# A change to a kernel

A Trainium2 kernel in raw Bass. Each change is traced through the code before it is run; then its result is given, and at the end why.

## The inputs

The reference program's inputs, by name, type and shape:

~~~text
L0_attn_hidden_states: float32 [4, 1024, 128]
L0_attn_w_q: float32 [1024, 128]
L0_attn_w_k: float32 [256, 128]
L0_attn_w_v: float32 [256, 128]
L0_attn_w_o: float32 [128, 1024]
L0_attn_w_kgen: float32 [3, 128]
L0_attn_b_kgen: float32 [3]
L0_attn_w_conv: float32 [128, 1, 3]
L0_attn_b_conv: float32 [128]
L0_ffn_Wr: float32 [128, 8]
L0_ffn_br: float32 [8]
L0_ffn_W1: float32 [8, 128, 512]
L0_ffn_b1: float32 [8, 512]
L0_ffn_W2: float32 [8, 512, 128]
L0_ffn_b2: float32 [8, 128]
L1_attn_Wqkv: float32 [1536, 128]
L1_attn_Wo: float32 [128, 512]
L1_ffn_router_w: float32 [128, 16]
L1_ffn_router_b: float32 [16]
L1_ffn_w1: float32 [16, 128, 256]
L1_ffn_b1: float32 [16, 256]
L1_ffn_w2: float32 [16, 256, 128]
L1_ffn_b2: float32 [16, 128]
~~~

## The kernel

This version passes the check below. Parts that the changes do not touch are left out, as marked.

~~~python
from contextlib import ExitStack
import numpy as np
import concourse.bass as bass
from concourse import mybir
F32, BF16, F16, U32 = (mybir.dt.float32, mybir.dt.bfloat16, mybir.dt.float16, mybir.dt.uint32)
ALU = mybir.AluOpType
ACT = mybir.ActivationFunctionType
AX = mybir.AxisListType.X
# ... lines 9 to 14 stand in the diff
                 pos_t, out):
    B, S, C = x_in.shape
    D = 64
    NH = w_q.shape[0] // D
    NKV = w_k.shape[0] // D
    REP = NH // NKV
    T = S // P
    NT = B * T
    HALF = T // 2
    NCH = S // D
    OC = 2 * (D + 1)
    NS = 18
    E0, F0 = wr0.shape[1], w1_0.shape[2]
    E1, F1 = wr1.shape[1], w1_1.shape[2]
    NH1 = w_o1.shape[1] // D
# ... lines 30 to 34 left out
    for name, w in names:
        col[name] = n
        n += w.shape[0] * w.shape[1] // C
    WCOLS = n
    ctx = ExitStack()
    with ctx:
# ... lines 41 to 44 left out
        ps = ctx.enter_context(nc.psum_tensor("ps", [P, 8, BANK], F32))
        x_sb = sb("x_sb", [P, NT, C])
        xnt = sb("xnt", [P, B, S + 2])
# ... lines 48 to 50 left out
        hcur = sb("hcur", [P, S])
        g_cur = sb("g_cur", [P, T, C])
        kst = sb("kst", [P, NKV, S], F16)
        kst2 = sb("kst2", [P, NKV, S], F16)
        vbd = sb("vbd", [P, NKV, T, OC])
        qhi = [sb(f"qhi{i}", [P, S], F16) for i in range(2)]
# ... lines 57 to 59 left out
        weighted_sb = [sb(f"weighted{i}", [P, NCH, D]) for i in range(2)]
# ... lines 61 to 103 left out
        share = sb("share", [P, NT, E1])
        carry = sb("carry", [P, NT, E1])
        top8 = sb("top8", [P, NT, 8])
        acc = sb("acc", [P, 4, C])
        def named(*names):
            return [sem(name) for name in names]
# ... lines 110 to 112 left out
        ident_ready, pool_step, consts_ready, spread_ready, zeros_ready = named(
            "ident_ready", "pool_step", "consts_ready", "spread_ready", "zeros_ready")
        w_psum, w_copied = named("w_psum", "w_copied")
        dve_step, centered, squared, var_ready, std_ready, normed, xt_psum, xt_copied = named(
            "dve_step", "centered", "squared", "var_ready", "std_ready", "normed", "xt_psum", "xt_copied")
# ... lines 118 to 124 left out
        s_psum, s_max, mhi_ready, m_ready, mt_psum, mt_ready = named(
            "s_psum", "s_max", "mhi_ready", "m_ready", "mt_psum", "mt_ready")
        st_psum, e_ready, pv_psum, inv_ready, sumw_ready, coef_ready, weighted_a, weighted_b, weighted = named(
            "st_psum", "e_ready", "pv_psum", "inv_ready", "sumw_ready", "coef_ready", "weighted_a",
            "weighted_b", "weighted")
        tree_step, chunks_summed, total_ready = named("tree_step", "chunks_summed", "total_ready")
        tinv_ready, att_normed, at_psum, at_ready, y_psum, prod_ready, x_ready = named(
            "tinv_ready", "att_normed", "at_psum", "at_ready", "y_psum", "prod_ready", "x_ready")
        logits_psum, shifted, r_exp, share_ready, st_psum1, e_ready1 = named(
# ... lines 134 to 139 stand in the diff
        h1_ready, v1_psum, v1_ready, w1_ready, qk_psum, qkf_ready, qk_hi, qk_ready = named(
            "h1_ready", "v1_psum", "v1_ready", "w1_ready", "qk_psum", "qkf_ready", "qk_hi", "qk_ready")
        s1_psum, s1_max, mhi1_ready, m1_ready, mt1_psum, mt1_ready, pv1_psum, inv1_ready, att1_ready = named(
            "s1_psum", "s1_max", "mhi1_ready", "m1_ready", "mt1_psum", "mt1_ready", "pv1_psum", "inv1_ready",
            "att1_ready")
        at1_psum, at1_ready, y1_psum, prod1_ready, x1_ready = named(
            "at1_psum", "at1_ready", "y1_psum", "prod1_ready", "x1_ready")
        flat1 = big1[:].rearrange("p a b c -> p (a b c)")
        flat2 = big2[:].rearrange("p a b -> p (a b)")
        up_w = flat1[:, 0:E1 * F1].rearrange("p (e f) -> p e f", e=E1)
# ... lines 150 to 156 stand in the diff
        v1 = vbd[:].rearrange("p k t c -> p (k t c)").rearrange("p (h t c) -> p h t c", h=NH1, t=T)
        NU = HALF + T
        LATE = [range(0, 0), range(0, 3), range(3, 6), range(6, 8)]
        EARLY1 = [range(0, 0), range(0, 1), range(1, 2), range(2, 4)]
# ... lines 161 to 164 left out
        xn = big1[:].rearrange("p a b c -> p (a b c)")[:, 0:NT * C].rearrange("p (t c) -> p t c", c=C)
        sq = big1[:].rearrange("p a b c -> p (a b c)")[:, NT * C:2 * NT * C].rearrange("p (t c) -> p t c", c=C)
        wraw = big2[:].rearrange("p a b -> p (a b)")[:, 0:WCOLS]
        hmid = big2[:].rearrange("p a b -> p (a b)")[:, 0:F0 // P * S].rearrange("p (f t) -> p f t", f=F0 // P)
        MROWS = slice(D, D + 32)
        mt_ps = ps[:, 7, :].bitcast(F16)[:, 0:P]
        o_ps = ps[:, 4:7, 0:3 * OC].rearrange("p a (b c) -> p a b c", c=D + 1)
        s_ps = ps[:, 0:2, :].rearrange("p a b -> p (a b)")
        W1B = S // BANK
# ... lines 174 to 180 left out
        def chain(signal, ins, eng, tally):
            tally[0] += 1
            ins.then_inc(signal, 1)
            eng.wait_ge(signal, tally[0])
# ... lines 185 to 206 left out
        def _(sp):
# ... lines 208 to 210 left out
            for name, w in names:
                dst = wraw[:, col[name]:col[name] + w.shape[0] * w.shape[1] // C]
# ... lines 213 to 215 left out
                else:
                    sp.dma_start(dst, w).then_inc(weights_loaded, 16)
# ... lines 218 to 225 left out
            sp.dma_start(br1_sb[:], br1.rearrange("(a e) -> a e", a=1).to_broadcast([P, E1])).then_inc(pos_loaded, 16)
# ... lines 227 to 239 left out
            sp.wait_ge(x_ready, B * T)
            sp.dma_start(pos2[0:D, :], pos_t).then_inc(pos_loaded, 16)
            sp.dma_start(pos2[D:P, :], pos_t).then_inc(pos_loaded, 16)
            sp.wait_ge(xt_psum, 2 * B * W1B)
            sp.dma_start(up_w, w1_1.rearrange("e c f -> c e f")).then_inc(experts_loaded, 16)
            for f in range(F1 // P):
                sp.dma_start(down_w[:, :, f, :], w2_1[:, f * P:(f + 1) * P, :].rearrange("e p c -> p e c")).then_inc(experts_loaded, 16)
# ... lines 247 to 252 left out
        def _(pool):
            step = [0]
# ... lines 255 to 275 left out
            pool.nop().then_inc(chunks_summed, 2)
            pool.wait_ge(w_copied, WCOLS // BANK)
# ... lines 278 to 282 left out
            def stage_wq(H, g, j, p):
                pool.nop(nofuse=True)
                src = wt[:, bass.ds(col["q"] + g * REP * D + j * D, D)]
                nc.gpsimd.tensor_copy(wq_dup[p][:, 0:D], src)
                nc.gpsimd.tensor_copy(wq_dup[p][:, D:P], src).then_inc(wq_ready, 1)
            def sequence(b, more):
                pool.wait_ge(q_psum, START + b * NH * W1B)
                stage_wq(b * NH, 0, 0, 0)
                stage_wq(b * NH + 1, 0, 1, 1)
                def head(H, g, j, left):
                    if left >= 2:
                        pool.wait_ge(q_psum, START + (H + 1) * W1B)
                        stage_wq(H + 2, g, j + 2, j % 2)
                    for t in range(T):
                        n = H * T + t
                        w = weighted_sb[t % 2]
                        pool.wait_ge(weighted, START + n + 1)
# ... lines 300 to 303 left out
                        nc.gpsimd.tensor_tensor(w[:, 0:2, :], w[:, 0:2, :], w[:, 2:4, :], ALU.add).then_inc(tree_step, 1)
                        pool.wait_ge(tree_step, n * 3 + 3)
                        nc.gpsimd.tensor_tensor(big2[:, t, bass.ds(g * REP * D + j * D, D)], w[:, 0, :], w[:, 1, :],
# ... lines 307 to 313 stand in the diff
                def stage_qk(H, h, p):
                    pool.nop(nofuse=True)
                    for i, dst in enumerate((wq_dup[p][:], wk_dup[:, p, :])):
                        src = wt[:, bass.ds(col["qkv"] + h * 3 * D + i * D, D)]
                        nc.gpsimd.tensor_copy(dst[:, 0:D], src)
                        last = nc.gpsimd.tensor_copy(dst[:, D:P], src)
                    last.then_inc(w1_ready, 1)
                pool.wait_ge(qk_psum, START + b * NH1 * NP)
                stage_qk(b * NH1, 0, 0)
                stage_qk(b * NH1 + 1, 1, 1)
# ... lines 324 to 329 left out
        def _(act):
            for started in (g_ready, mt_ready, mt1_ready):
                act.nop().then_inc(started, START)
            def norm_act(L):
# ... lines 334 to 341 left out
                for u in range(B * W1B):
                    act.wait_ge(xt_psum, L * B * W1B + u + 1)
                    nc.scalar.copy(xnt[:, u // W1B, bass.ds(1 + u % W1B * BANK, BANK)], ps[:, u % 2, :]).then_inc(xt_copied, 1)
            norm_act(0)
            for u in range(WCOLS // BANK):
                act.wait_ge(w_psum, u + 1)
                nc.scalar.copy(wt[:, u * BANK:(u + 1) * BANK], ps[:, 2 + u % 2, :]).then_inc(w_copied, 1)
# ... lines 349 to 352 left out
            def copy_keys(b, kv):
# ... lines 354 to 356 left out
                nc.scalar.copy(kst2[0:D, kv, :], k_ps[0:D]).then_inc(k_hi, 1)
# ... lines 358 to 367 left out
            def sequence(b, more):
                def q_leading(H, p, i, bank):
                    act.wait_ge(q_psum, START + H * W1B + i + 1)
                    nc.scalar.mul(qhi[p][:, i * BANK:(i + 1) * BANK], ps[:, bank, :], SCALE).then_inc(q_hi, 1)
# ... lines 372 to 391 left out
                def take_values(g):
                    for t in (0, HALF):
                        nc.scalar.copy(vcur[:, t:t + HALF, :], vbd[:, g, t:t + HALF, :]).then_inc(vcur_ready, 1)
# ... lines 395 to 403 left out
                act.wait_ge(prod_ready, START + b * T)
                for t in range(T):
                    act.wait_ge(f2_psum, b * T + t + 1)
                    nc.scalar.activation(g_cur[:, t, :], ps[:, 2 + t % 2, 0:C], ACT.Silu).then_inc(g_ready, 1)
                max_rows(b * NH, 0, 0)
                exps(b * NH, 0, range(8))
                def head(H, g, j, left):
                    p = j % 2
                    max_rows(H, p, 1)
                    for t in range(T):
# ... lines 414 to 417 left out
                        elif left >= 1:
# ... lines 419 to 421 left out
                        if t >= HALF and left == 0 and more:
# ... lines 423 to 428 left out
                for t in range(T):
                    act.wait_ge(at_psum, b * T + t + 1)
                    a_ps = ps[:, 2 * (t % 2):2 * (t % 2) + 2, :].rearrange("p a b -> p (a b)")
                    if t >= 2:
                        act.wait_ge(y_psum, b * T + t - 1)
# ... lines 434 to 441 stand in the diff
                    act.wait_ge(b2_psum, u - 1)
                nc.scalar.copy(att_t[u % 2][0:E1, 0:4, :].rearrange("p a b -> p (a b)"), ps[0:E1, u % 2, :]).then_inc(ct_ready, 1)
                act.wait_ge(b2_psum, u + 1)
# ... lines 445 to 456 stand in the diff
                    act.wait_ge(v1_psum, b * T + t + 1)
                    nc.scalar.copy(v1[:, :, t, 0:D], ps[:, 4 + t % 2, :].rearrange("p (h d) -> p h d", d=D)).then_inc(v1_ready, 1)
                def leading(H, p, i):
                    which, half = PARTS[i]
                    cols = slice(half * BANK, (half + 1) * BANK)
                    act.wait_ge(qkf_ready, START + H * NP + i + 1)
                    if which == 0:
                        nc.scalar.mul(qhi[p][:, cols], qkf[0][:, cols], SCALE).then_inc(qk_hi, 1)
                    else:
                        nc.scalar.copy(kst[:, p, cols], qkf[1][:, cols])
                        nc.scalar.copy(kst2[0:D, p, cols], qkf[1][0:D, cols]).then_inc(qk_hi, 1)
                def max_rows1(H, p, half):
                    act.wait_ge(mt1_psum, START + H * 2 + half + 1)
                    for t in range(HALF):
                        c0 = half * BANK + t * P
                        last = nc.scalar.copy(q2[p][MROWS, c0:c0 + P], mt_ps[32 * t:32 * t + 32, :])
                    last.then_inc(mt1_ready, 1)
                def exps1(H, units, tiles_done=None):
                    for half, blk in units:
# ... lines 476 to 480 left out
                        nc.scalar.activation(big1[:, half, blk, c0:BANK], ps[:, 2 + blk % 2, c0:BANK],
                                             ACT.Exp).then_inc(e_ready1, 1)
                for p in range(2):
                    for i in range(NP):
                        leading(b * NH1 + p, p, i)
                max_rows1(b * NH1, 0, 0)
                exps1(b * NH1, UNITS[0])
                def head1(H, h, p, left):
                    max_rows1(H, p, 1)
                    for t in range(T):
                        if t < HALF:
                            exps1(H, [UNITS[1][i] for i in LATE[t]], H * T)
                        elif left >= 1:
# ... lines 494 to 496 left out
                        if t >= HALF and left >= 2:
                            leading(H + 2, p, t - HALF)
                each_head1(act, b, head1)
                for t in range(T):
                    act.wait_ge(at1_psum, b * T + t + 1)
                    if t >= 2:
                        act.wait_ge(y1_psum, b * T + t - 1)
                    nc.scalar.copy(att_t[t % 2][:, 0:4, :].rearrange("p a b -> p (a b)"), ps[:, t % 2, :]).then_inc(at1_ready, 1)
# ... lines 505 to 513 stand in the diff
            dve.wait_ge(ident_ready, 1)
            do(nc.vector.tensor_copy(ident_h[:], ident[:]))
            do(nc.vector.tensor_reduce(row_chunk[:], ident[:].rearrange("p (s c) -> p c s", c=16), AX, ALU.add))
            nc.vector.tensor_copy(ident_f16[:], ident[:])
            dve.wait_ge(zeros_ready, 1)
            for kv in range(NKV):
                last = nc.vector.tensor_copy(kst2[MROWS, kv, :].rearrange("p (c k) -> p c k", k=D),
# ... lines 521 to 524 left out
            def norm_dve(L):
                bs = lambda b: slice(b * T, (b + 1) * T)
                for b in range(B):
# ... lines 528 to 530 left out
                    do(nc.vector.tensor_scalar(stat[:, 1, bs(b)], stat[:, 0, bs(b)], 1.0 / C, None, ALU.mult))
                    nc.vector.tensor_tensor(xn[:, bs(b), :], x_sb[:, bs(b), :], wide(stat[:, 1, bs(b)], C),
                                            ALU.subtract).then_inc(centered, 1)
                for b in range(B):
                    dve.wait_ge(squared, L * B + b + 1)
                    do(nc.vector.tensor_reduce(stat[:, 0, bs(b)], sq[:, bs(b), :], AX, ALU.add))
                    nc.vector.tensor_scalar(stat[:, 2, bs(b)], stat[:, 0, bs(b)], 1.0 / C, EPS, ALU.mult,
# ... lines 538 to 545 left out
            for b in range(B):
                dve.wait_ge(xt_copied, W1B * (b + 1))
                do(nc.vector.tensor_reduce(stat[:, 1, b:b + 1], xnt[:, b, 1:S + 1], AX, ALU.add))
            nc.vector.tensor_scalar(ctx_mean[:], stat[:, 1, 0:B], 1.0 / S, None, ALU.mult).then_inc(ctx_ready, 1)
# ... lines 550 to 562 left out
            def convolve(b, k):
# ... lines 564 to 567 left out
                else:
                    dve.wait_ge(conv_step, b * 2 + k)
                    first = 0 if k == 1 else 2
# ... lines 571 to 573 left out
            def keys_rest(b, kv):
                dve.wait_ge(k_hi, b * NKV + kv + 1)
                k_ps = ps[:, 2 * (kv % 2):2 * (kv % 2) + 2, :].rearrange("p a b -> p (a b)")
                nc.vector.tensor_tensor(kst[D:P, kv, :], k_ps[D:P], kst[D:P, kv, :], ALU.subtract).then_inc(k_ready, 1)
# ... lines 578 to 581 left out
            def sequence(b, more):
                def q_rest(H, p, i, bank):
                    cols = slice(i * BANK, (i + 1) * BANK)
                    dve.wait_ge(q_hi, H * W1B + i + 1)
                    nc.vector.scalar_tensor_tensor(out=q2[p][0:D, cols], in0=ps[0:D, bank, :], scalar=SCALE,
                                                   in1=qhi[p][0:D, cols], op0=ALU.mult,
                                                   op1=ALU.subtract).then_inc(q_ready, 1)
                def maxima(H, t, bank=0):
                    dve.wait_ge(s_psum, H * T + t + 1)
                    if t % HALF == 0:
                        dve.wait_ge(m_ready, START + H * 2 + t // HALF)
# ... lines 593 to 595 left out
                    if t % HALF == HALF - 1:
# ... lines 597 to 602 left out
                        nc.vector.tensor_tensor(mhl[:, :, 16:32], negm[:], mhl[:, :, 0:16], ALU.subtract).then_inc(m_ready, 1)
# ... lines 604 to 608 left out
                def head(H, g, j, left):
                    for t in range(T):
# ... lines 611 to 621 left out
                        nc.vector.tensor_tensor(w[:, 12:16, :], o_ps[:, 2, 0:4, 0:D], wide(coef[:, 12:16], D),
                                                ALU.mult).then_inc(weighted_a, 1)
                        nc.vector.tensor_tensor(w[:, 0:6, :], o_ps[:, 0, :, 0:D], wide(coef[:, 0:6], D),
                                                ALU.mult).then_inc(weighted_b, 1)
                        nc.vector.tensor_tensor(w[:, 6:12, :], o_ps[:, 1, :, 0:D], wide(coef[:, 6:12], D),
                                                ALU.mult).then_inc(weighted, 1)
# ... lines 628 to 631 left out
                        if left == 0 and more:
                            if t == 0:
                                dve.wait_ge(q_psum, START + (H + 1) * W1B)
# ... lines 635 to 638 left out
                    nc.vector.tensor_reduce(total[:, bass.ds(g * REP + j, 1), :].rearrange("p a t -> p (a t)"),
# ... lines 640 to 651 left out
                for t in range(T):
                    dve.wait_ge(y_psum, b * T + t + 1)
                    nc.vector.tensor_tensor(prod[t % 2][:], ps[:, 4 + t % 2, 0:C], g_cur[:, t, :], ALU.mult).then_inc(prod_ready, 1)
                    dve.wait_ge(prod_ready, START + b * T + t + 1)
                    xt = x_sb[:, bass.ds(b * T + t, 1), :].rearrange("p a c -> p (a c)")
                    nc.vector.tensor_tensor(xt, xt, prod[t % 2][:], ALU.add).then_inc(x_ready, 1)
            each_sequence(dve, sequence)
# ... lines 659 to 664 stand in the diff
            rb = br1_sb[:].unsqueeze(1).to_broadcast([P, NT, E1])
            row = stat[:, 0, :]
            do(nc.vector.tensor_tensor(rt[0], logits, rb, ALU.add))
            do(nc.vector.tensor_reduce(row, rt[0], AX, ALU.max))
            nc.vector.tensor_tensor(rt[0], rt[0], wide(row, E1), ALU.subtract).then_inc(shifted, 1)
# ... lines 670 to 672 left out
            do(nc.vector.tensor_tensor(rt[2], rt[1], wide(stat[:, 2, :], E1), ALU.mult))
            for t in range(NT):
                last = nc.vector.max(top8[:, t, :], rt[2][:, t, :])
            do(last)
            fourth = top8[:, :, 3:4].to_broadcast([P, NT, E1])
# ... lines 678 to 683 left out
            do(nc.vector.tensor_tensor(rt[5], rt[5], wide(stat[:, 3, :], E1), ALU.add))
            do(nc.vector.tensor_scalar(rt[6], rt[5], 4.0, None, ALU.is_le))
            do(nc.vector.tensor_tensor(rt[4], rt[4], rt[6], ALU.mult))
            do(nc.vector.tensor_tensor(rt[3], rt[3], rt[4], ALU.add))
            do(nc.vector.tensor_tensor(rt[2], rt[2], rt[3], ALU.mult))
# ... lines 689 to 710 stand in the diff
                    which, half = PARTS[i]
                    cols = slice(half * BANK, (half + 1) * BANK)
                    dve.wait_ge(qk_psum, START + H * NP + i + 1)
                    dve.wait_ge(qk_ready, NP + H * NP + i - NP + 1)
                    nc.vector.tensor_tensor(qkf[which][:, cols], ps[:, 6, :], pos2[:, cols],
                                            ALU.add).then_inc(qkf_ready, 1)
                def rest(H, p, i):
                    which, half = PARTS[i]
                    cols = slice(half * BANK, (half + 1) * BANK)
                    dve.wait_ge(qk_hi, H * NP + i + 1)
                    if which == 0:
                        nc.vector.scalar_tensor_tensor(out=q2[p][0:D, cols], in0=qkf[0][0:D, cols], scalar=SCALE,
                                                       in1=qhi[p][0:D, cols], op0=ALU.mult,
                                                       op1=ALU.subtract).then_inc(qk_ready, 1)
                    else:
                        nc.vector.tensor_tensor(kst[D:P, p, cols], qkf[1][D:P, cols], kst[D:P, p, cols],
                                                ALU.subtract).then_inc(qk_ready, 1)
                def maxima1(H, t):
                    dve.wait_ge(s1_psum, H * T + t + 1)
                    if t % HALF == 0:
                        dve.wait_ge(m1_ready, START + H * 2 + t // HALF)
                    nc.vector.tensor_reduce(negm1[:, t % HALF, :], s_ps[:, 0:(t + 1) * P], AX, ALU.max,
                                            negate=True).then_inc(s1_max, 1)
                    if t % HALF == HALF - 1:
# ... lines 735 to 740 left out
                        nc.vector.tensor_tensor(mhl[:, :, 16:17], negm1[:], mhl[:, :, 0:1],
                                                ALU.subtract).then_inc(m1_ready, 1)
# ... lines 743 to 747 left out
                for t in range(T):
                    maxima1(b * NH1, t)
                    if t < NP:
                        add_positions(b * NH1 + 1, t)
                    if 1 <= t <= NP:
                        rest(b * NH1 + 1, 1, t - 1)
                def head1(H, h, p, left):
                    for t in range(T):
# ... lines 756 to 763 left out
                        nc.vector.tensor_scalar(att1[:, t, bass.ds(h * D, D)], ps[:, 4 + t % 2, 0:D], zinv1[:, t:t + 1],
                                                None, ALU.mult).then_inc(att1_ready, 1)
# ... lines 766 to 770 left out
                for t in range(T):
                    dve.wait_ge(y1_psum, b * T + t + 1)
                    gt = gate1[:, bass.ds(b * T + t, 1), :].rearrange("p a c -> p (a c)")
                    nc.vector.tensor_tensor(prod[t % 2][:], ps[:, 4 + t % 2, 0:C], gt, ALU.mult).then_inc(prod1_ready, 1)
                    dve.wait_ge(prod1_ready, b * T + t + 1)
                    xt = x_sb[:, bass.ds(b * T + t, 1), :].rearrange("p a c -> p (a c)")
# ... lines 777 to 782 stand in the diff
                for u in range(B * W1B):
                    pe.wait_ge(normed, L * B + u // W1B + 1)
                    if u >= 2:
                        pe.wait_ge(xt_copied, L * B * W1B + u - 1)
# ... lines 787 to 792 left out
            for u in range(WCOLS // BANK):
# ... lines 794 to 811 left out
            pe.wait_ge(xt_copied, B * W1B)
            pe.wait_ge(w_copied, WCOLS // BANK)
# ... lines 814 to 835 left out
            def sequence(b, more):
# ... lines 837 to 862 left out
                def turn_maxima(H, half):
                    pe.wait_ge(m_ready, START + H * 2 + half + 1)
                    pe.wait_ge(mt_ready, START + H * 2 + half)
                    nc.tensor.transpose(mt_ps, mhl[:].rearrange("p a b -> p (a b)"), ident_f16[:]).then_inc(mt_psum, 1)
                def turned_scores(H, g, p, half, units, first=False):
                    for blk in units:
# ... lines 869 to 873 left out
                        dst = ps[:, 2 + blk % 2, :]
# ... lines 875 to 883 left out
                pe.wait_ge(prod_ready, START + b * T)
                hidden(range(4))
                for i in range(W1B):
                    pe.wait_ge(q_ready, b * NH * W1B + i + 1)
                    queries(b * NH + 1, 1, i, i)
                hidden(range(4, 8))
                pe.wait_ge(q_ready, (b * NH + 2) * W1B)
# ... lines 891 to 905 left out
                def head(H, g, j, left):
                    p = j % 2
                    g_next, p_next = (g, 1 - p) if j < REP - 1 else (g + 1, 1 - p)
                    for t in range(T):
                        n = H * T + t
                        for blk in range(T):
                            if blk == 0:
                                pe.wait_ge(weighted_a, START + n)
                            if blk == 2:
                                pe.wait_ge(weighted_b, START + n)
                            if blk == 5:
                                pe.wait_ge(weighted, START + n)
# ... lines 918 to 921 left out
                            bank, place = product_place(blk)
# ... lines 923 to 961 left out
                for t in range(T):
                    if t + 1 < T:
                        turn_output(t + 1)
                    if t >= 2:
                        pe.wait_ge(prod_ready, START + b * T + t - 1)
                    pe.wait_ge(at_ready, b * T + t + 1)
                    for f in range(8):
                        last = nc.tensor.matmul(ps[:, 4 + t % 2, 0:C], att_t[t % 2][:, f, :],
# ... lines 970 to 974 left out
            pe.wait_ge(xt_copied, 2 * B * W1B)
            pe.wait_ge(pos_loaded, 16 * 7)
            tile = lambda n: xnt[:, n // T, 1 + n % T * P:1 + (n % T + 1) * P]
            for n in range(NT):
                last = nc.tensor.matmul(ps[:, 6, n * E1:(n + 1) * E1], tile(n), wr1_sb[:], start=True, stop=True)
            last.then_inc(logits_psum, 1)
            pe.wait_ge(share_ready, 1)
            def turn_shares(u):
                if u >= 2:
                    pe.wait_ge(ct_ready, u - 1)
                for i in range(4):
                    last = nc.tensor.transpose(ps[0:E1, u % 2, i * P:(i + 1) * P], share[:, 4 * u + i, :], ident[:])
                last.then_inc(ct_psum, 1)
            turn_shares(0)
            for u in range(NT // 4):
                if u + 1 < NT // 4:
                    turn_shares(u + 1)
                pe.wait_ge(ct_ready, u + 1)
                if u >= 2:
                    pe.wait_ge(b2_ready, u - 1)
                for i in range(4):
                    last = nc.tensor.matmul(ps[:, 2 + u % 2, i * P:(i + 1) * P], att_t[u % 2][0:E1, i, :], b2_sb[:],
# ... lines 997 to 1032 stand in the diff
                    if t >= 2:
                        pe.wait_ge(v1_ready, b * T + t - 1)
                    wv = wt[:, col["qkv"]:col["qkv"] + NH1 * 3 * D].rearrange("p (h d) -> p h d", h=NH1)
                    nc.tensor.matmul(ps[:, 4 + t % 2, :], hcur[:, t * P:(t + 1) * P], wv[:, :, 2 * D:3 * D],
                                     start=True, stop=True).then_inc(v1_psum, 1)
                def project(H, p, i):
# ... lines 1039 to 1041 left out
                    pe.wait_ge(qkf_ready, START + H * NP + i)
                    nc.tensor.matmul(ps[:, 6, :], wq_dup[p][:] if which == 0 else wk_dup[:, p, :],
                                     hcur[:, half * BANK:(half + 1) * BANK], start=True, stop=True).then_inc(qk_psum, 1)
                def scores1(H, p, t, wait):
                    if wait:
                        pe.wait_ge(s1_max, H * T + t)
                    last_bank = t * P // BANK
                    for c in range(last_bank + 1):
                        n = min(BANK, (t + 1) * P - c * BANK)
                        last = nc.tensor.matmul(ps[:, c, 0:n], qhi[p][:, t * P:(t + 1) * P],
                                                kst[:, p, c * BANK:c * BANK + n], start=True, stop=(c < last_bank))
                    d = t * P % BANK
                    nc.tensor.matmul(ps[:, last_bank, d:d + P], ident_h[:], mask_qk[:], start=False,
                                     stop=True).then_inc(s1_psum, 1)
                def turn_maxima1(H, half):
                    pe.wait_ge(m1_ready, START + H * 2 + half + 1)
                    pe.wait_ge(mt1_ready, START + H * 2 + half)
                    nc.tensor.transpose(mt_ps, mhl[:].rearrange("p a b -> p (a b)"), ident_f16[:]).then_inc(mt1_psum, 1)
                def turned_scores1(H, p, units, first=False):
                    for half, blk in units:
# ... lines 1062 to 1065 left out
                        if not (first and blk < 2):
                            pe.wait_ge(e_ready1, u - 1)
                        dst = ps[:, 2 + blk % 2, c0:BANK]
                        kb = kst[:, p, blk * P:(blk + 1) * P]
                        q0 = half * BANK + c0
                        nc.tensor.matmul(dst, kb, qhi[p][:, q0:(half + 1) * BANK], start=True, stop=False)
                        last = nc.tensor.matmul(dst, kst2[:, p, blk * P:(blk + 1) * P], q2[p][:, q0:(half + 1) * BANK],
# ... lines 1073 to 1078 left out
                for i in range(NP):
                    project(b * NH1, 0, i)
                for t in range(T):
                    if t % HALF == 0:
                        pe.wait_ge(qk_ready, NP + b * NH1 * NP + (2 if t == 0 else NP))
                    scores1(b * NH1, 0, t, t > 0)
                    if t < NP:
                        project(b * NH1 + 1, 1, t)
                    if t == HALF - 1:
                        turn_maxima1(b * NH1, 0)
                    if t >= HALF:
                        turned_scores1(b * NH1, 0, UNITS[0][t - HALF:t - HALF + 1], first=True)
                def head1(H, h, p, left):
# ... lines 1092 to 1098 stand in the diff
                            if t % HALF != 0 and blk == t:
                                pe.wait_ge(e_ready1, H * NU + unit_index(half, blk) + 1)
                            last = nc.tensor.matmul(ps[:, 4 + t % 2, 0:D + 1],
                                                    big1[:, half, blk, bass.ds(t % HALF * P, P)],
                                                    v1[:, bass.ds(h, 1), blk, :].rearrange("p a c -> p (a c)"),
# ... lines 1104 to 1118 left out
                        elif left >= 1:
                            turned_scores1(H + 1, 1 - p, [UNITS[0][i] for i in EARLY1[t - HALF]])
                        if 1 <= t < NP and left >= 2:
                            project(H + 2, p, t)
# ... lines 1123 to 1129 stand in the diff
                        last = nc.tensor.transpose(ps[:, t % 2, f * P:(f + 1) * P], att1[:, t, f * P:(f + 1) * P], ident[:])
                    last.then_inc(at1_psum, 1)
                turn_output1(0)
                for t in range(T):
# ... lines 1134 to 1138 left out
                    for f in range(4):
                        last = nc.tensor.matmul(ps[:, 4 + t % 2, 0:C], att_t[t % 2][:, f, :],
# ... lines 1141 to 1166 left out
~~~

## The check

Each version is built for the chip and then run in the instruction-level simulator with its race detector on. The run must end, and the outputs must be finite and agree with the reference within bounds. A version can fail by a data race, a semaphore race, a deadlock, NaN or inf, wrong values, a read of memory that it has not written, or a refusal by the build. The simulator fills memory that was never written with NaN and refuses most reads of bytes that still belong to an earlier tile.

## Change 1, to the kernel above

~~~diff
--- before.py
+++ after.py
@@ -9,6 +9,7 @@
 P = 128
 BANK = 512
 START = 1
+PLACES = 2
 EPS = 1e-5
 def gated_layers(nc, x_in, w_q, w_k, w_v, w_o, w_kgen, b_kgen, w_conv, b_conv,
                  wr0, br0, w1_0, b1_0, w2_0, b2_0, w_qkv, w_o1, wr1, br1, w1_1, b1_1, w2_1, b2_1,
@@ -134,6 +135,8 @@
             "logits_psum", "shifted", "r_exp", "share_ready", "st_psum1", "e_ready1")
         ct_psum, ct_ready, b2_psum, b2_ready, experts_loaded = named(
             "ct_psum", "ct_ready", "b2_psum", "b2_ready", "experts_loaded")
+        x_hi_ready, x_lo_ready, w_hi_ready, w_lo_ready, mid_hi_ready, mid_lo_ready = named(
+            "x_hi_ready", "x_lo_ready", "w_hi_ready", "w_lo_ready", "mid_hi_ready", "mid_lo_ready")
         up_psum, up_ready, down_psum, acc_ready, gate1_ready, pos_loaded, ones_ready, masks_ready = named(
             "up_psum", "up_ready", "down_psum", "acc_ready", "gate1_ready", "pos_loaded", "ones_ready",
             "masks_ready")
@@ -150,7 +153,23 @@
         down_w = flat1[:, E1 * F1:2 * E1 * F1].rearrange("p (e f c) -> p e f c", e=E1, f=F1 // P)
         gate1 = flat2[:, 0:NT * C].rearrange("p (t c) -> p t c", c=C)
         att1 = flat2[:, NT * C:NT * C + T * NH1 * D].rearrange("p (t f) -> p t f", t=T)
-        mid1 = flat2[:, NT * C:NT * C + 4 * 2 * BANK].rearrange("p (a f t) -> p a f t", a=4, f=F1 // P)
+        FN = F1 // P * BANK
+        mid1 = flat2[:, NT * C:NT * C + 2 * FN].rearrange("p (a f t) -> p a f t", a=2, f=F1 // P)
+        mid_hi, mid_lo = [flat2[:, NT * C + (2 + i) * FN:NT * C + (3 + i) * FN].bitcast(F16)
+                          .rearrange("p (a f t) -> p a f t", a=2, f=F1 // P) for i in range(2)]
+        halves = vbd[:].rearrange("p k t c -> p (k t c)").bitcast(F16)
+        up_hi = halves[:, 0:E1 * F1].rearrange("p (e f) -> p e f", e=E1)
+        down_hi = halves[:, E1 * F1:2 * E1 * F1].rearrange("p (e f c) -> p e f c", e=E1, f=F1 // P)
+        x_hi = kst[:].rearrange("p b s -> p (b s)")
+        x_lo = kst2[:].rearrange("p b s -> p (b s)")
+        room = [weighted_sb[0][:].rearrange("p a b -> p (a b)").bitcast(F16),
+                weighted_sb[1][:].rearrange("p a b -> p (a b)").bitcast(F16), hcur[:].bitcast(F16), qhi[0][:], qhi[1][:]]
+        UP_LO = [(room[0], 0, E1 // 2), (room[1], E1 // 2, E1 // 2)]
+        DOWN_LO = [(room[2], 0, E1 // 2), (room[3], E1 // 2, E1 // 4), (room[4], 3 * E1 // 4, E1 // 4)]
+        def lesser(table, e):
+            for place, first, count in table:
+                if first <= e < first + count:
+                    return place[:, (e - first) * F1:(e - first + 1) * F1]
         rt = [flat2[:, NT * C + i * BANK:NT * C + (i + 1) * BANK].rearrange("p (t e) -> p t e", e=E1)
               for i in range(7)]
         qkf = [w[:].rearrange("p a b -> p (a b)") for w in weighted_sb]
@@ -307,7 +326,8 @@
                                                 ALU.add).then_inc(chunks_summed, 1)
                 each_head(pool, b, head)
             each_sequence(pool, sequence)
-            pool.wait_ge(x_ready, B * T)
+            pool.wait_ge(acc_ready, PLACES * 4 + NT // 4 * E1 * 4)
+            chain(pool_step, nc.gpsimd.memset(kst2[D:P, 0:2, :], 0.0), pool, step)
             chain(pool_step, nc.gpsimd.memset(kst2[MROWS, 0:2, :], 1.0), pool, step)
             nc.gpsimd.memset(v1[:, :, :, D:D + 1], 1.0).then_inc(ones_ready, 1)
             with pool.Fori(0, B) as b:
@@ -434,8 +454,14 @@
                     nc.scalar.copy(att_t[t % 2][:].rearrange("p a b -> p (a b)"), a_ps).then_inc(at_ready, 1)
             each_sequence(act, sequence)
             norm_act(1)
+            for b in range(B):
+                act.wait_ge(xt_copied, B * W1B + (b + 1) * W1B)
+                nc.scalar.copy(x_hi[:, b * S:(b + 1) * S], xnt[:, b, 1:S + 1]).then_inc(x_hi_ready, 1)
             act.wait_ge(shifted, 1)
             nc.scalar.activation(rt[1], rt[0], ACT.Exp).then_inc(r_exp, 1)
+            act.wait_ge(experts_loaded, 16 * 3)
+            nc.scalar.copy(up_hi, up_w).then_inc(w_hi_ready, 1)
+            nc.scalar.copy(down_hi, down_w).then_inc(w_hi_ready, 1)
             for u in range(NT // 4):
                 act.wait_ge(ct_psum, u + 1)
                 if u >= 2:
@@ -445,12 +471,17 @@
                 nc.scalar.copy(gate1[:, 4 * u:4 * u + 4, :].rearrange("p a b -> p (a b)"), ps[:, 2 + u % 2, :]).then_inc(b2_ready, 1)
             with act.Fori(0, NT // 4) as k:
                 for e in range(E1):
+                    n = k * E1 + e
                     for f in range(F1 // P):
-                        u = k * E1 * 2 + e * 2 + f
-                        act.wait_ge(up_psum, u + 1)
-                        nc.scalar.activation(mid1[:, e % 4, f, :], ps[:, 2 * (e % 2) + f, :], ACT.Gelu,
+                        act.wait_ge(up_psum, n * 2 + f + 1)
+                        if f == 0:
+                            act.wait_ge(mid_lo_ready, PLACES + n - 1)
+                        nc.scalar.activation(mid1[:, e % 2, f, :], ps[:, 2 * (e % 2) + f, :], ACT.Gelu,
                                              bias=b1_sb[:, f, e:e + 1]).then_inc(up_ready, 1)
-            act.wait_ge(acc_ready, START + NT // 4 * E1 * 4)
+                    act.wait_ge(up_ready, n * 2 + 2)
+                    act.wait_ge(down_psum, PLACES + n - 1)
+                    nc.scalar.copy(mid_hi[:, e % 2], mid1[:, e % 2]).then_inc(mid_hi_ready, 1)
+            act.wait_ge(acc_ready, PLACES * 4 + NT // 4 * E1 * 4)
             nc.scalar.activation(gate1, gate1, ACT.Silu).then_inc(gate1_ready, 1)
             with act.Fori(0, B) as b:
                 for t in range(T):
@@ -505,9 +536,11 @@
         @block.vector
         def _(dve):
             step = [0]
-            for started in (prod_ready, m_ready, weighted, weighted_a, weighted_b, acc_ready, m1_ready, qkf_ready):
+            for started in (prod_ready, m_ready, weighted, weighted_a, weighted_b, m1_ready, qkf_ready):
                 dve.nop().then_inc(started, START)
-            dve.nop().then_inc(att1_ready, 2)
+            dve.nop().then_inc(att1_ready, PLACES)
+            dve.nop().then_inc(mid_lo_ready, PLACES)
+            dve.nop().then_inc(acc_ready, PLACES * 4)
             dve.nop().then_inc(qk_ready, NP)
             def do(ins):
                 chain(dve_step, ins, dve, step)
@@ -659,6 +692,10 @@
             dve.wait_ge(x_ready, B * T)
             norm_dve(1)
             do(nc.vector.memset(mhl[:], 0.0))
+            for b in range(B):
+                dve.wait_ge(x_hi_ready, b + 1)
+                nc.vector.tensor_tensor(x_lo[:, b * S:(b + 1) * S], xnt[:, b, 1:S + 1], x_hi[:, b * S:(b + 1) * S],
+                                        ALU.subtract).then_inc(x_lo_ready, 1)
             dve.wait_ge(logits_psum, 1)
             dve.wait_ge(pos_loaded, 16 * 7)
             logits = ps[:, 6, :].rearrange("p (t e) -> p t e", e=E1)
@@ -689,22 +726,38 @@
             do(nc.vector.tensor_reduce(stat[:, 1, :], rt[2], AX, ALU.add))
             do(nc.vector.reciprocal(stat[:, 2, :], stat[:, 1, :]))
             nc.vector.tensor_tensor(share[:], rt[2], wide(stat[:, 2, :], E1), ALU.mult).then_inc(share_ready, 1)
+            for i, (table, whole, leading) in enumerate(((UP_LO, up_w, up_hi),
+                                                         (DOWN_LO, down_w.rearrange("p e f c -> p e (f c)"),
+                                                          down_hi.rearrange("p e f c -> p e (f c)")))):
+                dve.wait_ge(w_hi_ready, i + 1)
+                for place, first, count in table:
+                    nc.vector.tensor_tensor(place.rearrange("p (e f) -> p e f", e=count), whole[:, first:first + count, :],
+                                            leading[:, first:first + count, :], ALU.subtract).then_inc(w_lo_ready, 1)
             dve.wait_ge(share_ready, 1)
-            dve.wait_ge(b2_ready, NT // 4)
-            with dve.Fori(0, NT // 4) as k:
+            def split_middle(n, place):
+                dve.wait_ge(mid_hi_ready, n + 1)
+                nc.vector.tensor_tensor(mid_lo[:, place], mid1[:, place], mid_hi[:, place],
+                                        ALU.subtract).then_inc(mid_lo_ready, 1)
+            def chunk(k, more):
                 for e in range(E1):
-                    dve.wait_ge(down_psum, k * E1 + e + 1)
+                    if more or e < E1 - 1:
+                        split_middle(k * E1 + e + 1, (e + 1) % 2)
+                    dve.wait_ge(down_psum, PLACES + k * E1 + e + 1)
                     for t in range(4):
                         n = k * E1 * 4 + e * 4 + t
                         whole = gate1[:, bass.ds(k * 4 + t, 1), :].rearrange("p a c -> p (a c)")
                         src = whole if e == 0 else acc[:, t, :]
                         dst = whole if e == E1 - 1 else acc[:, t, :]
-                        if e > 0:
-                            dve.wait_ge(acc_ready, START + n - 3)
+                        dve.wait_ge(acc_ready, PLACES * 4 + n - 3)
                         nc.vector.scalar_tensor_tensor(
                             out=dst, in0=ps[:, 4 + e % 2, t * C:(t + 1) * C],
                             scalar=share[:, bass.ds(k * 4 + t, 1), e:e + 1].rearrange("p a c -> p (a c)"), in1=src,
                             op0=ALU.mult, op1=ALU.add).then_inc(acc_ready, 1)
+            split_middle(0, 0)
+            dve.wait_ge(b2_ready, NT // 4)
+            with dve.Fori(0, NT // 4 - 1) as k:
+                chunk(k, True)
+            chunk(NT // 4 - 1, False)
             with dve.Fori(0, B) as b:
                 nc.vector.tensor_copy(hcur[:], xnt[:, b, 1:S + 1]).then_inc(h1_ready, 1)
                 def add_positions(H, i):
@@ -777,6 +830,7 @@
                     nc.vector.tensor_tensor(xt, xt, prod[t % 2][:], ALU.add).then_inc(x1_ready, 1)
         @block.tensor
         def _(pe):
+            pe.nop().then_inc(down_psum, PLACES)
             for started in (q_psum, pv_psum, mt_psum, qk_psum, mt1_psum, pv1_psum):
                 pe.nop().then_inc(started, START)
             def norm_pe(L):
@@ -997,36 +1051,45 @@
                                             start=True, stop=True)
                 last.then_inc(b2_psum, 1)
             pe.wait_ge(b2_ready, NT // 4)
-            pe.wait_ge(experts_loaded, 16 * 3)
-            with pe.Fori(0, B) as b, pe.Fori(0, W1B) as half:
-                k = b * W1B + half
-                chunk = xnt[:, b, bass.ds(1 + half * BANK, BANK)]
-                def up(e):
+            pe.wait_ge(x_lo_ready, B)
+            pe.wait_ge(w_lo_ready, len(UP_LO) + len(DOWN_LO))
+            def up(k, e, wait=True):
+                for f in range(F1 // P):
+                    if wait:
+                        pe.wait_ge(up_ready, (k * E1 + e) * 2 + f - 3)
+                    dst = ps[:, 2 * (e % 2) + f, :]
+                    tokens = bass.ds(k * BANK, BANK)
+                    hi, lo = up_hi[:, e, f * P:(f + 1) * P], lesser(UP_LO, e)[:, f * P:(f + 1) * P]
+                    nc.tensor.matmul(dst, hi, x_hi[:, tokens], start=True, stop=False)
+                    nc.tensor.matmul(dst, hi, x_lo[:, tokens], start=False, stop=False)
+                    nc.tensor.matmul(dst, lo, x_hi[:, tokens], start=False, stop=True).then_inc(up_psum, 1)
+            def down(k, e):
+                n = k * E1 + e
+                pe.wait_ge(mid_lo_ready, PLACES + n + 1)
+                pe.wait_ge(acc_ready, (PLACES + n - 1) * 4)
+                for t in range(4):
+                    dst = ps[:, 4 + e % 2, t * C:(t + 1) * C]
                     for f in range(F1 // P):
-                        u = k * E1 * 2 + e * 2 + f
-                        if e >= 2:
-                            pe.wait_ge(up_ready, u - 3)
-                        nc.tensor.matmul(ps[:, 2 * (e % 2) + f, :], up_w[:, e, f * P:(f + 1) * P], chunk,
-                                         start=True, stop=True).then_inc(up_psum, 1)
-                def down(e):
-                    n = k * E1 + e
-                    pe.wait_ge(up_ready, n * 2 + 2)
-                    if e >= 2:
-                        pe.wait_ge(acc_ready, START + n * 4 - 4)
-                    for t in range(4):
-                        for f in range(F1 // P):
-                            last = nc.tensor.matmul(ps[:, 4 + e % 2, t * C:(t + 1) * C],
-                                                    mid1[:, e % 4, f, t * P:(t + 1) * P], down_w[:, e, f, :],
-                                                    start=(f == 0), stop=(f == F1 // P - 1))
-                    last.then_inc(down_psum, 1)
-                pe.wait_ge(acc_ready, START + k * E1 * 4)
-                up(0)
+                        hi, lo = mid_hi[:, e % 2, f, t * P:(t + 1) * P], mid_lo[:, e % 2, f, t * P:(t + 1) * P]
+                        w_hi, w_lo = down_hi[:, e, f, :], lesser(DOWN_LO, e)[:, f * C:(f + 1) * C]
+                        nc.tensor.matmul(dst, hi, w_hi, start=(f == 0), stop=False)
+                        nc.tensor.matmul(dst, hi, w_lo, start=False, stop=False)
+                        last = nc.tensor.matmul(dst, lo, w_hi, start=False, stop=(f == F1 // P - 1))
+                last.then_inc(down_psum, 1)
+            def chunk(k, more):
                 for e in range(E1):
-                    if e + 1 < E1:
-                        up(e + 1)
-                    down(e)
+                    if e + 2 < E1:
+                        up(k, e + 2)
+                    elif more:
+                        up(k + 1, e + 2 - E1)
+                    down(k, e)
+            up(0, 0, wait=False)
+            up(0, 1, wait=False)
+            with pe.Fori(0, NT // 4 - 1) as k:
+                chunk(k, True)
+            chunk(NT // 4 - 1, False)
             pe.wait_ge(ones_ready, 1)
-            pe.wait_ge(acc_ready, START + NT // 4 * E1 * 4)
+            pe.wait_ge(acc_ready, PLACES * 4 + NT // 4 * E1 * 4)
             with pe.Fori(0, B) as b:
                 pe.wait_ge(h1_ready, b + 1)
                 for t in range(T):
@@ -1092,7 +1155,7 @@
                     for t in range(T):
                         n = H * T + t
                         half = t // HALF
-                        pe.wait_ge(att1_ready, 2 + n - 1)
+                        pe.wait_ge(att1_ready, PLACES + n - 1)
                         for blk in range(t + 1):
                             if t % HALF == 0:
                                 pe.wait_ge(e_ready1, H * NU + unit_index(half, blk) + 1)
@@ -1123,7 +1186,7 @@
                 each_head1(pe, b, head1)
                 def turn_output1(t):
                     if t == 0:
-                        pe.wait_ge(att1_ready, 2 + (b + 1) * NH1 * T)
+                        pe.wait_ge(att1_ready, PLACES + (b + 1) * NH1 * T)
                     if t >= 2:
                         pe.wait_ge(at1_ready, b * T + t - 1)
                     for f in range(4):
~~~

### Trace

1. The diff in order.
   - Constant `PLACES = 2` and six new semaphores.
   - `mid1` shrinks to two places. `mid_hi` and `mid_lo` are F16 views of `flat2`; `up_hi` and `down_hi` alias `vbd`; `x_hi` and `x_lo` alias `kst` and `kst2`. The low weight parts alias `weighted_sb`, `hcur` and `qhi`.
   - Pool waits on the last `acc_ready` instead of `x_ready`, and gains a zero memset of `kst2[D:P, 0:2]`.
   - ACT gains copies into `x_hi`, `up_hi`, `down_hi` and `mid_hi`, and its Gelu loop is recast.
   - DVE start counts change. It gains `x_lo`, low weights and `split_middle`, and its accumulation loop is split into a Fori plus a last chunk.
   - PE starts `down_psum` at 2. Its `up` and `down` become three F16 matmuls each, pipelined two experts ahead, on banks 0-3 and 4-5.
   - `att1_ready` swaps 2 for `PLACES`, which is the same value.

2. Sizes. `LATE` runs over HALF=4, so T=8 and S=1024 (W1B=2). `logits = ps[:, 6, :]` gives NT*E1=512. `v1` splits `vbd` into 8 heads of 65 columns over 8 tiles, so NKV=4 and `vbd` holds 4*8*130=4160 floats. `big1` shows 2*8*512=8192 floats, and C=128. With F1=256, E1=16, NT=32 and B=4 fit all of these. Then:
   - `up_hi` plus `down_hi` take 8192 halves of 8320.
   - `x_hi` takes 4096 halves of `kst`'s 4*1024.
   - The middle ends at 4096+2048+1024+1024=8192, exactly `big2`'s 8 by 1024.
   - `weighted_sb` and `hcur` each hold 2048 halves, or 8 experts; each `qhi` holds 1024, or 4.

   `UP_LO` has 8+8 and `DOWN_LO` has 8+4+4 experts. All bounds hold.

3. Is `x_hi` written while layer 0 still reads `kst`? ACT waits `xt_copied, B * W1B + (b + 1) * W1B`, that is 10, 12, 14, 16. Those layer 1 transposes need `normed`, and DVE begins that norm after `x_ready, B * T`, the end of all attention. The order holds. DVE's `x_lo` waits `x_hi_ready, b + 1`, which also covers ACT's writes of `xnt`. PE waits `x_lo_ready, B`.

4. Who fills the weights? SP's three loads (one `up_w`, two `down_w`) give `experts_loaded` 48, and ACT waits `16 * 3`. The two ACT copies raise `w_hi_ready` to 1 and 2, and DVE waits `i + 1`. Five subtractions give `w_lo_ready` 5, and PE waits 2+3. PE lost its own `experts_loaded` wait, but it no longer reads the F32 weights.

   The borrowed rooms raise a question: can Pool still be reading `weighted_sb`? Pool's last addition reads `w` and writes the `big2` tile from which layer 0's output is made. The exact consumer wait is in lines left out, but `x_ready` rests on that data. `hcur`, `qhi` and `vbd` belong to attention work that is also before `x_ready`.

5. The `rt` tiles overlap the new middle: `mid1` covers rt[0..3], `mid_hi` covers rt[4] and rt[5], `mid_lo` covers rt[6]. The first Gelu follows the first `up`, which follows `b2_ready` and thus `share_ready`; DVE's final routing read is the instruction that raises `share_ready`. Nothing is overwritten early.

6. Middle semaphores, n = k*16+e.
   - Gelu n waits `mid_lo_ready, PLACES + n - 1`. For n=0 that is 1 against a start of 2. For n=2 it is 3, met by split 0. For n=127 it is 128, met by split 125. The place n-2 has been read by split n-2, which itself followed ACT's copy.
   - `mid_hi` waits `up_ready, n * 2 + 2`, the Gelu pair, and `down_psum, PLACES + n - 1`. For n=2 that is 3, after down 0.
   - Split n waits `mid_hi_ready, n + 1`, so it inherits down n-2 before overwriting `mid_lo`.
   - Down n waits `mid_lo_ready, PLACES + n + 1`, so both halves exist.

7. PSUM. Up n writes banks 2*(e%2)+f after `up_ready` 2n+f-3. For n=2, f=0 that is 1, exactly Gelu (0,0). At k=1, e=0 (n=16) it is 29, Gelu (14,0). The first two ups skip the wait, but `b2_ready` puts ACT's last reads of banks 0-3 behind them. Down n waits `acc_ready` 4n+4; with start 8 that is 8+4(n-1), all four reads of expert n-2. For n=127 it is 512. The Trainium skill's PSUM page warns of two engines in one bank at once; these counts separate them.

   Does `start` in the four column groups of one down bank damage sums? The same page says `first_mm` clears bits, not data, over the bank. Each group finishes its six matmuls before the next starts, so finished columns stay.

8. Deadlock? PE order is up 0, up 1, up 2, down 0, up 3, down 1. Up 2 needs Gelu 0. Down 0 needs split 0, issued by DVE before its `b2_ready` wait. DVE then runs split 1, accumulation 0, split 2, accumulation 1. Split 2 needs `mid_hi` 2, which needs down 0, already possible. In general split n+1 needs down n-1, and down n-1 needs split n-1 and accumulation n-3, both earlier. At e=14 and 15, `up(k + 1, e + 2 - E1)` takes experts 0 and 1 of the next chunk, and `split_middle(k*16+16, 0)` matches the even place. The last chunk with `more` false stops both at expert 127. The counts close.

9. Accumulator. Operation n waits `PLACES * 4 + n - 3`, so operation n-4 on the same `acc[:, t]` is complete; n=0 asks 5 of 8. This now also covers e=0 of a later chunk overwriting `acc` read by e=15. The final count is 8+512=520, which Pool, ACT and PE all await.

10. Return of the borrowed buffers. Pool's memsets of `kst2` and `v1` follow 520, hence every matmul. The zero memset covers partitions 64-127, then the chained ones memset covers 64-95, so their overlap is ordered and rows 96-127 return to zero. Rows 0-63 and all of `kst` for p=0,1 are refilled by `leading`. `hcur`, `weighted_sb` as `qkf`, and `qhi` are rewritten by DVE, or by ACT behind `qkf_ready`, after the last accumulation. `ones_ready` now comes later, but Pool depends only on `acc_ready`, so no cycle arises.

11. Legality and values. Matmul operands are F16 pairs into F32 PSUM, GpSimd touches only SBUF, and DVE's splits read SBUF. Dropping lo*lo leaves an error near 2^-22, and small low parts in F16 cost around 1e-6 relative. Routing still uses F32 `xnt`.

12. The forecast is a pass. The riskiest new access is `x_lo` in `kst2`, which dirties rows 64-127; `nc.gpsimd.memset(kst2[D:P, 0:2, :], 0.0)` and the chained ones memset, behind the final `acc_ready`, restore them. Remaining doubt lies in the unseen Pool-to-DVE order on `weighted_sb`.

Verdict before the run: it passes the check (chance of passing: 85 in 100).

### Result

The version passed the check.

## Why change 1 passed

A near version failed with a data race:

~~~text
RaceCondition: Single-core race (core 0)
WRITE(acc) without proper synchronization with prior op READ(acc) which is DVE instruction #4393, but this WRITE is only synchronized with DVE instructions through #4392.
[cut]
~~~

From that version to this one:

~~~diff
--- before.py
+++ after.py
@@ -749,6 +749,5 @@
                         src = whole if e == 0 else acc[:, t, :]
                         dst = whole if e == E1 - 1 else acc[:, t, :]
-                        if e > 0:
-                            dve.wait_ge(acc_ready, PLACES * 4 + n - 3)
+                        dve.wait_ge(acc_ready, PLACES * 4 + n - 3)
                         nc.vector.scalar_tensor_tensor(
                             out=dst, in0=ps[:, 4 + e % 2, t * C:(t + 1) * C],
~~~

The place most easily broken is the reuse of `acc[:, t, :]` at a chunk boundary. The last expert of a chunk (e=15) reads it as `src` while writing `whole`; expert 0 of the next chunk then writes it as `dst`.

In the kernel before this change, PE's `pe.wait_ge(acc_ready, START + k * E1 * 4)` held each chunk until all earlier accumulations had finished. The change pipelines across chunks and removes that wait.

The new version holds the reuse with the unconditional `dve.wait_ge(acc_ready, PLACES * 4 + n - 3)`. At n=64 it asks for 69. The count starts at 8 and stands at 69 only once operation 60, the read of `acc[:, 0, :]`, is complete.

The near version skipped this wait at e=0. There the remaining order comes through `down_psum`: down 16 waited for `acc_ready` 68, operation 59, one short. The message fits: a WRITE of `acc` against a READ by DVE #4393, synchronized only through #4392. That #4393 is operation 60 is likely; the message names only `acc` and the instructions. #4392 need not be operation 59, since `split_middle(k * E1 + e + 1, (e + 1) % 2)` puts split 16 between operations 59 and 60, and down 16 does wait for that split through `mid_lo_ready`.

The deciding rule comes from the message: the checker requires a write on DVE to be ordered, by a wait or an explicit drain, after an earlier DVE instruction's read of the same bytes.

On a chip. No chip run of this version is shown, and a pass in the simulator leaves that open.

The trace in hindsight. The forecast was right. Step 9 decided it: it placed the wait at operation n-4 and said that it "now also covers e=0 of a later chunk", which is the access of the near version. Step 4 rests on left-out lines for Pool's reads of `weighted_sb`, and step 11's error sizes are estimates. The pass settles both for this check: no race was reported, and the values lay within bounds. Step 12 put its weight on `x_lo` in `kst2`, which no run shown here tests separately; the near run tests the wait of step 9.

To carry over. When a change pipelines work across chunks and drops a per-chunk barrier, recheck each accumulator whose first write in a chunk was guarded only by that barrier, and count whether the remaining waits reach the last read of the chunk before.
